# A change to a kernel

A Trainium2 kernel in raw Bass. Each change is traced through the code before it is run; then its result is given, and at the end why.

## The inputs

The reference program's inputs, by name, type and shape:

~~~text
x: float32 [8, 112, 256]
ctx_1024: float32 [8, 375, 256]
g_xattn: float32 [2]
g_ffn: float32 [2]
L0_xattn_Wq: float32 [256, 256]
L0_xattn_Wkv: float32 [256, 512]
L0_xattn_Wp: float32 [256, 256]
L0_xattn_bp: float32 [256]
L0_xattn_ln_g: float32 [16]
L0_xattn_ln_b: float32 [16]
L0_ffn_weight: float32 [256, 256]
L0_ffn_aux_weight1: float32 [256, 256]
L0_ffn_aux_weight2: float32 [256, 256]
L0_ffn_bias: float32 [256]
L1_xattn_Wq1: float32 [256, 512]
L1_xattn_Wk1: float32 [256, 512]
L1_xattn_Wv1: float32 [256, 512]
L1_xattn_Wk2: float32 [256, 512]
L1_xattn_Wv2: float32 [256, 512]
L1_xattn_Wo: float32 [512, 256]
L1_xattn_bo: float32 [256]
L1_ffn_gate_w: float32 [8, 256]
L1_ffn_gate_up_proj: float32 [8, 2048, 256]
L1_ffn_down_proj: float32 [8, 256, 1024]
~~~

## The kernel

This version passes the check below. Parts that the changes do not touch are left out, as marked.

~~~python
import itertools
import numpy as np
import concourse.bass as bass
from concourse import mybir
from contextlib import ExitStack
F = mybir.dt.float32
FR = mybir.dt.float32r
I32 = mybir.dt.int32
U32 = mybir.dt.uint32
ALU = mybir.AluOpType
ACT = mybir.ActivationFunctionType
AX = mybir.AxisListType
NB, NQ, NC, D = 8, 112, 375, 256
H0, H1 = 16, 8
NT = NB * NQ
NE, NI = 8, 1024
KT1 = [(0, 112), (112, 125), (237, 125), (362, 125)]
EPS = 1e-5
NO_ROW = 4096
ROW = D + 2
class Order:
    def __init__(self):
        self.entries, self.ordinal, self.total = [], {}, {}
    def put(self, stage, *i):
        self.total[stage] = self.total.get(stage, 0) + 1
        self.ordinal[(stage, *i)] = self.total[stage]
        self.entries.append((stage, *i))
    def n(self, stage, *i):
        return self.ordinal[(stage, *i)]
class Engine:
    def __init__(self, eng):
        self.eng, self.met = eng, [{}]
    def wait_ge(self, sem, value):
        if self.met[-1].get(sem.name, 0) < value:
            self.eng.wait_ge(sem, value)
            self.met[-1][sem.name] = value
def matmul3(e, out, a, b, start, stop):
    (ah, al), (bh, bl) = a, b
    e.matmul(out, ah, bh, start=start, stop=False)
    e.matmul(out, ah, bl, start=False, stop=False)
    return e.matmul(out, al, bh, start=False, stop=stop)
def f_(ap):
    return ap.bitcast(F)
NPAIR = NB * H1 // 2
LAST_A = 2 * NB - 1
SPLIT_FROM = 2
PAIRED = [(n, f) for n in range(NB, 2 * NB) for f in range(H1 // 2)]
NQUAD = NB * H0 // 4
BANK_USERS = ("xt", "kp", "v", "spk", "spq", "qt2", "ff0", "ff1", "ff2", "k1", "q1", "v1", "obT", "awT", "wo", "f2",
              "rt0", "rt4", "rb")
def emptied_by(stage, *i):
    other = {"rb": "rbc", "obT": "aw", "awT": "aT", "rt0": "rt1", "rt4": "rt5"}
    if stage in ("wo", "f2"):
        return "res", i[0] % NB, 2 if stage == "f2" else 1 if i[0] < NB else 3
    if stage in ("kp", "v"):
        return {"kp": "kq", "v": "vc"}[stage], i[0], i[1]
    return (other.get(stage, stage + "c"), *i)
QUAD = ((-0.75, "S0"), (0.52, "max0"), (3.51, "qt2"), (3.89, "qt2c"), (7.55, "st"), (8.59, "ex"), (10.69, "V0"))
FIRST = ((-30, "stats0", 0), (-29.76, "rs0", 0), (-29, "wq"), (-24.69, "norm", 0, 0), (-25, "gain"),
# ... lines 60 to 69 left out
PREP = ((-37.87, "cs"), (-35.37, "norm", 0), (-32.44, "kp", 1, 0), (-32.74, "xt", 0), (-30.56, "xtc", 0),
# ... lines 71 to 74 left out
VALUES = ((-14.52, "v", 1, 0), (-13.63, "vc", 1), (-0.32, "v", 0, 0), (2.34, "v", 0, 1), (6.34, "vc", 0))
# ... lines 76 to 79 left out
PAIR = ((0.31, "S"), (3.2, "sc"), (9.69, "T"), (13.33, "V"))
PAIR_LAST = ((-1.33, "S"), (4.41, "T"), (9.45, "V"))
# ... lines 82 to 92 left out
TAIL_LAST = ((1.58, "rv"), (4.84, "rb"), (6.92, "rbc"), (8.1, "aT"), (9.72, "wo"), (10.67, "res", 3),
             (12.58, "stats", 3), (13.49, "norm", 3), (14.22, "xt", 3), (14.48, "xtc", 3), (18.76, "rt0"),
             (18.07, "rt1"), (18.88, "rt2"), (19.96, "rt3"), (22.21, "rt4"), (24.61, "rt5"))
SPLIT = ((4.0, 0), (4.72, 1), (6.9, 2), (15.65, 3), (15.74, 4), (22.13, 5))
WARM = {("kp", 0, 1, 0): 36, ("spk", 0, 0): 26, ("spk", 0, 2): 24, ("xt", NB - 1, 3): 18, ("rt4", NB - 1): 26, ("xin", 0): 56}
def attention_order():
    order, timed = Order(), []
    TQ, TP, TL = 5.5, 6.4, 4.4
    T1 = TQ * NQUAD + 4
    def at(time, *entry):
        timed.append((time, len(timed), entry))
# ... lines 104 to 137 left out
def expert_order():
# ... lines 139 to 146 left out
    for c in range(3):
        put("load", 2, c)
    put("xin", 0)
    units = [(x, dc) for x in range(NE) for dc in range(4)]
    for i in range(len(units) + 2):
        if i < len(units):
# ... lines 153 to 156 left out
            if dc == 2 and x + 1 < NE:
                put("xin", x + 1)
                if x + 2 < NE:
                    put("pair", x + 2)
# ... lines 161 to 183 left out
def build(nc, A, out):
    ctx = ExitStack()
    with ctx:
        def sb(name, shape, dt=F):
            return ctx.enter_context(nc.sbuf_tensor(name, shape, dt))
        sems = {}
        def s(name):
            if name not in sems:
                sems[name] = ctx.enter_context(nc.semaphore("s_" + name))
            return sems[name]
        def overlay(size, *groups):
            made = {}
            for group in groups:
                with ExitStack() as own:
                    for name, n, dt in group:
                        made[name] = own.enter_context(nc.sbuf_tensor(name, [128, n], dt))
            sb(groups[0][0][0] + "_all", [128, size])
            return made
        ps = ctx.enter_context(nc.psum_tensor("ps", [128, 8, 512], F))
        ident = sb("ident", [128, 128])
        X = sb("X", [NQ, NB, D])
        XN = sb("XN", [NQ, NB, ROW])
# ... lines 206 to 213 left out
        B = overlay(30720,
# ... lines 215 to 224 left out
        def tile(name, *shape):
            a = B[name][0:shape[0], :]
            if len(shape) == 3:
                a = a.rearrange("p (a b) -> p a b", a=shape[1])
            if len(shape) == 4:
                a = a.rearrange("p (a b c) -> p a b c", a=shape[1], b=shape[2])
            return a
        CT, ZT = tile("CT", 128, 2, 3000), tile("ZT", 128, 4 * ROW)
        KT = [tile(f"KT{i}", 128, 4, 376) for i in range(2)]
        QA, QB = ([tile(f"{n}{i}", 128, 448) for i in range(2)] for n in ("QA", "QB"))
        KN = [tile(f"KN{i}", 125, 4, 512) for i in range(2)]
        kraw = tile("kraw", 125, 2, 512)
        V0 = [tile(f"V0{i}", 125, 3, 512) for i in range(2)]
        KK = [tile(f"KK{i}", 128, 8, 488) for i in range(2)]
        QL = [tile(f"QL{i}", 128, 2, 4, NQ) for i in range(2)]
        VV = [tile(f"VV{i}", 125, 4, 512) for i in range(2)]
        W1 = {n: tile(n, 128, 2, 512) for n in w1n}
        WO = tile("WO", 128, 4, 256)
        WR, WL = [B[f"WR{i}"] for i in range(3)], [B[f"WL{i}"] for i in range(3)]
        WH = [B[f"WH{i}"] for i in range(2)]
        WS, XGf = overlay(3584, [("WS", 3584, F)], [("XGf", 3584, FR)]).values()
        XTf, XTo = overlay(1792, [("XT", 1792, F)], [("XTo", 1536, FR)]).values()
        XT = XTf[:, :].rearrange("p (a b) -> p a b", a=2)
        def cols(o, a, b):
            return WS[:, o:o + a * b].rearrange("p (a b) -> p a b", a=a)
        Wq0, Wkv, Wp = cols(0, 2, 256), cols(512, 2, 512), cols(1536, 2, 256)
        FW = [cols(2048 + 512 * i, 2, 256) for i in range(3)]
        GW = sb("GW", [128, 2, NE])
        bias = sb("bias", [NQ, 3, D])
        PF = sb("P", [128, 5120])
        P = PF[0:NQ, 0:2048].rearrange("p (a b) -> p a b", a=4)
        PT = PF[:, 2048:4736].rearrange("p (a b) -> p a b", a=6)
        PQ = PF[0:125, 1088:5120].rearrange("p (a b) -> p a b", a=3)
# ... lines 258 to 268 left out
        FT, FC = (S2[:, o:o + 512].rearrange("p (a b) -> p a b", a=2) for o in (2048, 2560))
        tt = sb("tt", [NQ, 2, D])
        G, Bt = (S2[0:NQ, i * 256:(i + 1) * 256] for i in range(2))
        CS = [tile(f"CS{i}", 128, 2, 2, 376) for i in range(2)]
# ... lines 273 to 275 left out
        R = {n: sb("r_" + n, [NQ, NB, NE]) for n in ("p", "e1", "o1", "e2", "o2", "p2", "m", "t", "u")}
# ... lines 277 to 284 left out
        tri, ones = sq[0:NQ, 0, 0:NQ], sq[0:NQ, 1, 0:NQ]
        XN2s = [(t[0:NQ, 0:k * ROW].rearrange("p (a b) -> p a b", a=k), k) for t, k in
                ((B["XN2a"], 5), (B["XN2b"], 1), (S2[:, 3072:4096], 2))]
        XN2 = [t[:, i, :] for t, k in XN2s for i in range(k)]
        EX = sb("EX", [128, NE, 3, 2])
        rows_i = sb("rows_i", [128, NE, 3], I32)
        xs = nc.dram_tensor("xs", [NE * NT, ROW], F).ap()
        result = out.rearrange("b q d -> (b q) d")
        def weight(x, t_):
            return EX[:, x, t_, 0:1]
        def result_rows(x, t_):
            return bass.IndirectOffsetOnAxis(ap=rows_i[:, x, t_:t_ + 1], axis=0)
        def scatter_add(e, rows, src):
            return e.indirect_dma_start(result, rows, src, None, bounds_check=NT - 1, oob_is_err=False, compute_op=ALU.add)
        PTf = PF[:, 1536:5120]
        HS = PTf[:, 0:1024]
        SG, H32 = (PTf[:, o:o + 1024].rearrange("p (a b) -> p a b", a=2) for o in (1024, 2048))
        HT = HTf[:, 0:3072].rearrange("p (j v n) -> p j v n", j=3, v=2)
        HTo = (HTf[:, 3072:4096], XTo[:, 0:1024])
        XGT = XGf[:, 0:2048].rearrange("p (j v n) -> p j v n", j=2, v=2)
        XGTo = XTo[:, 1024:1536].rearrange("p (v n) -> p v n", v=2)
        YSo = PTf[:, 3072:3328]
        YS = cols(2048, 4, 256)
        XG = PF[:, 0:1280].rearrange("p (a b) -> p a b", a=5)
# ... lines 309 to 318 left out
        def bank(*entry):
            return 5 + bank_use[entry][0]
        def bank_sem(*entry):
            return s(f"bank{bank_use[entry][0]}")
        def emptied(*entries):
            values = {}
            for entry in entries:
                k, n = bank_use[entry]
                values[k] = max(values.get(k, 0), n)
            return [(s(f"bank{k}"), v) for k, v in values.items()]
        PAIRS = [(0, 1), (2, 3), (4, 7)]
        pair_use = {}
        for entry in moe.entries:
            if entry[0] in ("xin", "up"):
                pair_use[entry] = len(pair_use)
        def pair_done(*entry):
            u = pair_use[entry]
            return s(f"pair{u % 3}"), u // 3 + 1
        def pair(n, f):
            return (n - NB) * (H1 // 2) + f
        def scores_of(n):
            return pair(n, H1 // 2)
        def first_layer_left(w, b):
            w.wait_ge(s("st"), 4 * (NB - 1 + b))
            w.wait_ge(s("av0"), 4 * (NB - 1 + b))
        def split_done(x, c):
            return s("wl"), 6 * x + c + 1
        ONES_SET, PS_SET, ZT_SET, KV_SET, Q_SET, G_SET = 2, 6, 6, 12, 18, 20
        ID_SET, MH_SET, V0_SET, KN1_SET, PAD_SET = 2, 3, 8, 10, 12
        def heads(tile_):
            return tile_.rearrange("p (h d) -> p h d", d=32)
        def keep_warm(e, w, *entry):
            w.wait_ge(s("pool0"), ID_SET)
            for _ in range(WARM.get(entry, 0)):
                e.transpose(ps[:, 0, 0:128], ident[:, :], ident[:, :])
        def context0(e, to, b, j, cs):
            off = j * 125
            for k in range(2):
                if b < SPLIT_FROM:
                    t = e.matmul(to, CT[:, k, b * NC + off:b * NC + off + 125], Wkv[:, k, cs], start=(k == 0),
                                 stop=(k == 1))
                else:
                    t = matmul3(e, to, [CS[b % 2][:, v, k, off:off + 125] for v in range(2)],
                                [W_[:, k, cs] for W_ in Wkvs], k == 0, k == 1)
            return t
        def tensor_attention(e, w):
            def take(*entry):
                k, n = bank_use[entry]
                if n > 1:
                    w.wait_ge(s(f"bank{k}"), n - 1)
                return 5 + k
            for stage, *i in order.entries:
# ... lines 371 to 427 left out
                elif stage == "S0":
                    q, = i
                    b, k = divmod(q, 4)
                    if q >= 2:
                        w.wait_ge(s("ex"), q - 1)
                    if k == 0:
                        for sem_, v in emptied(*(("spk", b, j) for j in range(3)), ("spq", b)):
# ... lines 435 to 460 left out
                elif stage == "V0":
                    q, = i
                    b, k = divmod(q, 4)
                    w.wait_ge(s("ex"), q + 1)
                    if k == 0:
                        if b:
# ... lines 467 to 547 left out
                elif stage == "S":
# ... lines 549 to 551 left out
                    if p == 0:
                        w.wait_ge(s("smax"), NQUAD)
                        w.wait_ge(s("ex"), NQUAD)
                    else:
                        w.wait_ge(s("prob"), 2 * p)
# ... lines 557 to 664 left out
                    t = e.matmul(ps[0:NQ, bk, 8:16], ones[:, :], R["m"][:, b, :], start=True, stop=True)
                    t.then_inc(s("rt4"), 1)
        def tensor_experts(e, w):
            w.wait_ge(s("prob"), 2 * NPAIR)
            w.wait_ge(s("pt_act"), NPAIR)
            w.wait_ge(s("pt_dve"), NPAIR)
            w.wait_ge(s("aT1"), NB)
            for sem_, v in emptied(*bank_use):
                w.wait_ge(sem_, v)
            count = []
            for stage, *i in moe.entries:
                keep_warm(e, w, stage, *i)
                if stage == "xin":
                    x, = i
                    u, j = pair_use[(stage, x)], x % 2
                    bk = PAIRS[u % 3][0]
                    if u >= 3:
                        w.wait_ge(s(f"pair{u % 3}"), u // 3)
                    for t_ in range(2):
                        w.wait_ge(s(f"xg{2 * j + t_}"), 32 * (x // 2 + 1))
                        for k in range(2):
                            t = e.transpose(ps[:, bk, k * 256 + t_ * 128:k * 256 + t_ * 128 + 128],
                                            XG[:, 2 * j + t_, k * 128:(k + 1) * 128], ident[:, :])
                    t.then_inc(s("xin"), 1)
                elif stage == "up":
                    x, dc = i
                    if dc == 2:
                        count.append(count_of(e, w, x))
                    u, j = pair_use[(stage, x, dc)], x % 2
                    if u >= 3:
                        w.wait_ge(s(f"pair{u % 3}"), u // 3)
                    w.wait_ge(*pair_done("xin", x))
                    for part in range(2):
                        for c2 in range(2):
                            for k in range(2):
                                o = k * 2048 + part * 1024 + (2 * dc + c2) * 128
                                w.wait_ge(*split_done(x, o // 1024))
                                t = matmul3(e, ps[:, PAIRS[u % 3][part], c2 * 256:(c2 + 1) * 256],
                                            [WH[x % 2][:, o:o + 128], WL[x % 3][:, o:o + 128]],
                                            [XGT[:, j, v, k * 256:(k + 1) * 256] for v in range(2)], k == 0, k == 1)
                        t.then_inc(s("gate" if part == 0 else "up"), 1)
                elif stage == "down":
                    x, dc = i
                    u = 4 * x + dc
                    w.wait_ge(s("hid"), u + 1)
                    w.wait_ge(*split_done(x, 4 + dc // 2))
                    for t_ in range(2):
                        if dc == 0 and x > 0:
                            w.wait_ge(s(f"yc{t_}"), x)
                        for c2 in range(2):
                            o, wo = c2 * 256 + t_ * 128, 4096 + (2 * dc + c2) * 256
                            t = matmul3(e, ps[:, 5 + t_, 0:256], [HT[:, u % 3, v, o:o + 128] for v in range(2)],
                                        [WH[x % 2][:, wo:wo + 256], WL[x % 3][:, wo:wo + 256]],
                                        dc == 0 and c2 == 0, dc == 3 and c2 == 1)
                        t.then_inc(s("down"), 1)
                elif stage == "over":
                    x, = i
                    with e.If(count[x] > 256):
                        w.met.append(dict(w.met[-1]))
                        pairs_out(w, x)
                        w.wait_ge(s("yc0"), x + 1)
                        w.wait_ge(s("yc1"), x + 1)
                        w.wait_ge(s("xg4"), 32 * (x + 1))
                        tensor_tile(e, w, (WH[x % 2], WL[x % 3]), x)
                        w.met.pop()
                    skipped(e, s("tile_pe"), 6 * x, 6)
                elif stage == "far":
                    count.append(count_of(e, w, NE))
                    with e.If(count[NE] > 384):
                        w.met.append(dict(w.met[-1]))
                        for x in range(NE):
                            with e.If(count[x] > 384):
                                w.met.append(dict(w.met[-1]))
                                pairs_out(w, NE - 1)
                                w.wait_ge(s("yc0"), NE)
                                w.wait_ge(s("yc1"), NE)
                                w.wait_ge(s("far_wl"), 6 * (x + 1))
                                for k in range(4):
                                    w.wait_ge(s("far_x"), 32 * (4 * x + k + 1))
                                    tensor_tile(e, w, (WH[0], WL[0]), NE + 4 * x + k)
                                w.met.pop()
                            skipped(e, s("tile_pe"), 6 * (NE + 4 * x), 24)
                        w.met.pop()
        def counts(e, w):
            return [count_of(e, w, x) for x in range(NE + 1)]
        def count_of(e, w, x):
            w.wait_ge(s("cnt"), 1)
            return e.value_load(cnt[0:1, x:x + 1], min_val=0, max_val=NT)
        def pairs_out(w, x):
            before = [pair_use[q] for q in moe.entries[:moe.entries.index(("over", x))] if q in pair_use]
            for k in range(3):
                w.wait_ge(s(f"pair{k}"), 1 + max(u // 3 for u in before if u % 3 == k))
        def sent_before(w, x, k):
            if k:
                w.wait_ge(s(f"far_y{x}"), 16 * k)
            else:
                w.wait_ge(s("tile_y"), 16 * NE)
                w.wait_ge(s("far_done"), x)
        def skipped(e, sem, before, by):
            with e.Else():
                if before:
                    e.wait_ge(sem, before)
                e.sem_inc(sem, by)
        def tensor_tile(e, w, W, k):
            pe, act, dve = s("tile_pe"), s("tile_act"), s("tile_dve")
            for c in range(2):
                t = e.transpose(ps[:, 5, c * 128:(c + 1) * 128], XG[:, 4, c * 128:(c + 1) * 128], ident[:, :])
            t.then_inc(pe, 1)
            w.wait_ge(dve, 5 * k + 1)
            for q in range(2):
                for part in range(2):
                    for z in range(2):
                        o = z * 2048 + part * 1024 + q * 512
                        t = matmul3(e, ps[:, 2 * q + part, :], [XGTo[:, v, z * 128:(z + 1) * 128] for v in range(2)],
                                    [W_[:, o:o + 512] for W_ in W], z == 0, z == 1)
                t.then_inc(pe, 1)
            for q, bk in ((0, 4), (1, 7)):
                w.wait_ge(dve, 5 * k + 2 + q)
                for c in range(4):
                    t = e.transpose(ps[:, bk, c * 128:(c + 1) * 128], HS[:, (4 * q + c) * 128:(4 * q + c + 1) * 128],
                                    ident[:, :])
                t.then_inc(pe, 1)
            for c in range(8):
                w.wait_ge(dve, 5 * k + 4 + c // 4)
                t = matmul3(e, ps[:, 6, 0:256], [HTo[v][:, c * 128:(c + 1) * 128] for v in range(2)],
                            [W_[:, 4096 + c * 256:4352 + c * 256] for W_ in W], c == 0, c == 7)
            t.then_inc(pe, 1)
            w.wait_ge(act, 6 * k + 6)
        def vector_start(e, w):
            e.memset(KN[0], 0.0).then_inc(s("dve0"), 1)
            w.wait_ge(s("dve0"), 1)
            e.memset(KN[0][:, 0:3, :].rearrange("p t (h d) -> p (t h) d", d=32)[:, :, 16:17], 1.0).then_inc(s("dve0"), 1)
            e.memset(ps[:, 5:8, :], 0.0).then_inc(s("dve0"), 1)
            e.memset(ZT, 0.0).then_inc(s("dve0"), 1)
            e.memset(ps[:, 2:4, :], 0.0).then_inc(s("dve0"), 1)
            w.wait_ge(s("dve0"), 4)
            e.memset(ZT.rearrange("p (a b) -> p a b", b=ROW)[:, :, D + 1:ROW], float(NO_ROW)).then_inc(s("dve0"), 1)
            centre_weights(e, w, Wkv, "in_Wkv", PS_SET)
        def centre_weights(e, w, W, what, at):
            w.wait_ge(s(what), 16)
            for k in range(2):
                h = W[:, k, 0:256].rearrange("p (h d) -> p h d", d=16)
                e.tensor_reduce(S2[:, 960:976], h, AX.X, ALU.add).then_inc(s("dve0"), 1)
                w.wait_ge(s("dve0"), at + 1)
                e.tensor_scalar(S2[:, 976:992], S2[:, 960:976], 1.0 / 16, None, ALU.mult).then_inc(s("dve0"), 1)
                w.wait_ge(s("dve0"), at + 2)
                e.tensor_tensor(h, h, S2[:, 976:992].unsqueeze(2).to_broadcast([128, 16, 16]),
                                ALU.subtract).then_inc(s("dve0"), 1)
                at += 3
            w.wait_ge(s("dve0"), at)
# ... lines 815 to 970 left out
        def context_split(stage, b):
            return b - SPLIT_FROM + 1 if stage == "cs" else NB - SPLIT_FROM + b + 1
        def weights_split(stage, k):
            if stage == "wkv":
                cs = slice(256 * k, 256 * k + 256)
                return Wkv[:, :, cs], Wkvs[0][:, :, cs], Wkvs[1][:, :, cs], k + 1
            return W1["Wv2" if k else "Wk2"], *W2s[k], k + 3
        radd_order = [(x[1], x[2] if x[0] == "res" else 2) for x in order.entries
                      if x[0] == "radd" or x[0] == "res" and x[2] != 2]
        def radd_value(b, r):
            return radd_order.index((b, r)) + 1
        def keys_copy(e, w, b, j):
            w.wait_ge(s("spk"), o_("spk", b, j))
            if b >= 2:
                w.wait_ge(s("sc0"), 4 * (b - 1))
                w.wait_ge(s("st"), 4 * (b - 1))
            dst = KT[b % 2][:, :, j * 125:(j + 1) * 125]
            src = ps[:, bank("spk", b, j), 0:500].rearrange("p (g n) -> p g n", g=4)
            if j == 2:
                t = e.activation(dst, src, ACT.Copy)
            else:
                t = e.tensor_copy(dst, src)
            t.then_inc(bank_sem("spk", b, j), 1)
# ... lines 994 to 1059 left out
        def first_of(e, w, at, src, v, eq, mx, oh):
            w.wait_ge(s("rchain"), at)
            e.tensor_reduce(v, src, AX.X, ALU.max).then_inc(s("rchain"), 1)
            w.wait_ge(s("rchain"), at + 1)
            e.scalar_tensor_tensor(eq, src, v, dec[:, :], ALU.is_equal, ALU.mult).then_inc(s("rchain"), 1)
            w.wait_ge(s("rchain"), at + 2)
            e.tensor_reduce(mx, eq, AX.X, ALU.max).then_inc(s("rchain"), 1)
            w.wait_ge(s("rchain"), at + 3)
            e.tensor_scalar(oh, eq, mx, None, ALU.is_equal).then_inc(s("rchain"), 1)
        def vector_experts(e, w):
# ... lines 1070 to 1079 left out
            for stage, *i in moe.entries:
                if stage == "split":
                    split_low(e, w, *i)
                elif stage == "xin":
                    x, = i
                    u, j = pair_use[(stage, x)], x % 2
                    w.wait_ge(s("xina"), x + 1)
                    e.tensor_tensor(XGT[:, j, 1, :], ps[:, PAIRS[u % 3][0], :], f_(XGT[:, j, 0, :]),
                                    ALU.subtract).then_inc(s(f"pair{u % 3}"), 1)
                elif stage == "up":
                    x, dc = i
                    u, n = pair_use[(stage, x, dc)], 4 * x + dc
                    w.wait_ge(s("up"), n + 1)
                    w.wait_ge(s("silu"), n + 1)
                    e.tensor_tensor(H32[:, n % 2, :], SG[:, n % 2, :], ps[:, PAIRS[u % 3][1], :],
                                    ALU.mult).then_inc(s(f"pair{u % 3}"), 1)
                elif stage == "hid":
                    x, n = i[0], 4 * i[0] + i[1]
                    w.wait_ge(s("hhi"), n + 1)
                    e.tensor_tensor(HT[:, n % 3, 1, :], H32[:, n % 2, :], f_(HT[:, n % 3, 0, :]),
                                    ALU.subtract).then_inc(s("hid"), 1)
                elif stage == "down" and i[1] == 3:
                    x, k = i[0], 2 * (i[0] % 2)
                    w.wait_ge(s("down"), 2 * (4 * x + 3) + 1)
                    if x >= 2:
                        w.wait_ge(s(f"y{k}"), 16 * (x // 2))
                    e.tensor_scalar(YS[:, k, :], ps[:, 5, 0:256], weight(x, 0), None, ALU.mult).then_inc(s("yc0"), 1)
                    if x == NE - 1:
                        w.wait_ge(s("down"), 8 * NE)
                        w.wait_ge(s(f"y{k + 1}"), 16 * (x // 2))
                        e.tensor_scalar(YS[:, k + 1, :], ps[:, 6, 0:256], weight(x, 1), None,
                                        ALU.mult).then_inc(s("yc1"), 1)
                elif stage == "over":
                    x, = i
                    with e.If(count[x] > 256):
                        w.met.append(dict(w.met[-1]))
                        vector_tile(e, w, x)
                        w.met.pop()
                    skipped(e, s("tile_dve"), 5 * x, 5)
                elif stage == "far":
                    with e.If(count[NE] > 384):
                        w.met.append(dict(w.met[-1]))
                        for x in range(NE):
                            with e.If(count[x] > 384):
                                w.met.append(dict(w.met[-1]))
                                for c in range(6):
# ... lines 1126 to 1139 left out
        def vector_tile(e, w, k):
            pe, act, dve = s("tile_pe"), s("tile_act"), s("tile_dve")
            w.wait_ge(act, 6 * k + 1)
            e.tensor_tensor(XGTo[:, 1, :], ps[:, 5, 0:256], f_(XGTo[:, 0, :]), ALU.subtract).then_inc(dve, 1)
            for q in range(2):
                w.wait_ge(pe, 6 * k + 2 + q)
                w.wait_ge(act, 6 * k + 2 + q)
                e.tensor_tensor(HS[:, q * 512:(q + 1) * 512], SG[:, q, :], ps[:, 2 * q + 1, :], ALU.mult).then_inc(dve, 1)
            for q, bk in ((0, 4), (1, 7)):
                o = slice(q * 512, (q + 1) * 512)
                w.wait_ge(act, 6 * k + 4 + q)
                e.tensor_tensor(HTo[1][:, o], ps[:, bk, :], f_(HTo[0][:, o]), ALU.subtract).then_inc(dve, 1)
        def split_low(e, w, x, c):
            cs = slice(c * 1024, (c + 1) * 1024)
            w.wait_ge(s("wh"), 6 * x + c + 1)
            e.tensor_tensor(WL[x % 3][:, cs], WR[x % 3][:, cs], f_(WH[x % 2][:, cs]),
                            ALU.subtract).then_inc(s("wl"), 1)
        def scalar_start(e, w):
            e.dma_start(CT[:, :, 0:375], A["ctxT"].rearrange("(k p) n -> p k n", p=128)[:, :, 0:375]).then_inc(s("in_ct0"), 16)
            e.dma_start(Wq0[:, :, :], A["L0_xattn_Wq"].rearrange("(k p) n -> p k n", p=128)).then_inc(s("in_Wq"), 16)
            e.dma_start(G, A["lng16"].partition_broadcast(NQ)).then_inc(s("in_g"), 16)
            e.dma_start(Bt, A["lnb16"].partition_broadcast(NQ)).then_inc(s("in_bt"), 16)
            e.dma_start(gt[:, 0:2], A["g_xattn"].partition_broadcast(128)).then_inc(s("in_gx"), 16)
            e.dma_start(gt[:, 2:4], A["g_ffn"].partition_broadcast(128)).then_inc(s("in_gf"), 16)
            w.wait_ge(s("in_gx"), 16)
            w.wait_ge(s("in_gf"), 16)
            e.activation(tg[:, :], gt[:, :], ACT.Tanh).then_inc(s("act0"), 1)
        def scalar_attention(e, w):
            for stage, *i in order.entries:
# ... lines 1169 to 1230 left out
                elif stage == "qt2c":
# ... lines 1232 to 1236 left out
                    e.activation(QB[b % 2][:, k * NQ:(k + 1) * NQ], ps[:, bank("qt2", q), 0:NQ],
                                 ACT.Copy).then_inc(bank_sem("qt2", q), 1)
                elif stage == "ex":
                    q, = i
                    w.wait_ge(s("st"), q + 1)
                    if q >= 3:
                        w.wait_ge(s("av0"), q - 2)
                    e.activation(PQ[:, q % 3, :].rearrange("p (g n) -> p g n", g=4), ps[0:125, 0:4, 0:3 * NQ],
                                 ACT.Exp).then_inc(s("ex"), 1)
                elif stage in ("ff0c", "ff1c", "ff2c"):
                    src = stage[:3]
# ... lines 1248 to 1328 left out
        def scalar_experts(e, w):
# ... lines 1330 to 1334 left out
            for stage, *i in moe.entries:
                if stage == "split":
# ... lines 1337 to 1339 left out
                    split_high(e, w, *i)
                elif stage == "xin":
                    x, = i
                    w.wait_ge(s("xin"), x + 1)
                    e.activation(XGT[:, x % 2, 0, :], ps[:, PAIRS[pair_use[(stage, x)] % 3][0], :],
                                 ACT.Copy).then_inc(s("xina"), 1)
                elif stage == "up":
                    x, dc = i
                    n = 4 * x + dc
                    w.wait_ge(s("gate"), n + 1)
                    if n >= 2:
                        w.wait_ge(s("hid"), n - 1)
                    e.activation(SG[:, n % 2, :], ps[:, PAIRS[pair_use[(stage, x, dc)] % 3][0], :],
                                 ACT.Silu).then_inc(s("silu"), 1)
                elif stage == "hid":
                    n = 4 * i[0] + i[1]
                    w.wait_ge(*pair_done("up", *i))
                    if n >= 3:
                        w.wait_ge(s("down"), 2 * (n - 2))
                    e.activation(HT[:, n % 3, 0, :], H32[:, n % 2, :], ACT.Copy).then_inc(s("hhi"), 1)
                elif stage == "down" and i[1] == 3 and i[0] < NE - 1:
                    x, k = i[0], 2 * (i[0] % 2) + 1
                    w.wait_ge(s("down"), 2 * (4 * x + 3) + 2)
                    if x >= 2:
                        w.wait_ge(s(f"y{k}"), 16 * (x // 2))
                    e.activation(YS[:, k, :], ps[:, 6, 0:256], ACT.Copy, scale=weight(x, 1)).then_inc(s("yc1"), 1)
                elif stage == "over":
                    x, = i
                    with e.If(count[x] > 256):
                        w.met.append(dict(w.met[-1]))
                        pairs_out(w, x)
                        if x:
                            w.wait_ge(s("tile_y"), 16 * x)
                        scalar_tile(e, w, x, x)
                        w.met.pop()
                    skipped(e, s("tile_act"), 6 * x, 6)
                elif stage == "far":
                    with e.If(count[NE] > 384):
                        w.met.append(dict(w.met[-1]))
                        for x in range(NE):
                            with e.If(count[x] > 384):
                                w.met.append(dict(w.met[-1]))
                                pairs_out(w, NE - 1)
                                w.wait_ge(s("far_w"), 48 * (x + 1))
                                for c in range(6):
# ... lines 1385 to 1389 left out
                                w.met.pop()
                            with e.Else():
                                e.wait_ge(s("tile_act"), 6 * (NE + 4 * x))
                                e.sem_inc(s("tile_act"), 24)
                                if x:
                                    e.wait_ge(s("far_wh"), 6 * x)
                                e.sem_inc(s("far_wh"), 6)
                        w.met.pop()
        def scalar_tile(e, w, k, x):
            pe, act = s("tile_pe"), s("tile_act")
            w.wait_ge(pe, 6 * k + 1)
            e.activation(XGTo[:, 0, :], ps[:, 5, 0:256], ACT.Copy).then_inc(act, 1)
            for q in range(2):
                w.wait_ge(pe, 6 * k + 2 + q)
                e.activation(SG[:, q, :], ps[:, 2 * q, :], ACT.Silu).then_inc(act, 1)
            for q, bk in ((0, 4), (1, 7)):
                w.wait_ge(pe, 6 * k + 4 + q)
                e.activation(HTo[0][:, q * 512:(q + 1) * 512], ps[:, bk, :], ACT.Copy).then_inc(act, 1)
            w.wait_ge(pe, 6 * k + 6)
            e.activation(YSo, ps[:, 6, 0:256], ACT.Copy, scale=weight(x, 2)).then_inc(act, 1)
        def split_high(e, w, x, c):
            cs = slice(c * 1024, (c + 1) * 1024)
            w.wait_ge(s(f"wg{x % 3}{c // 2}"), 16 * (x // 3 + 1))
            if x >= 2:
                w.wait_ge(s("down"), 8 * (x - 1))
            e.activation(WH[x % 2][:, cs], WR[x % 3][:, cs], ACT.Copy).then_inc(s("wh"), 1)
        def pool_start(e, w):
            e.memset(ident[:, :], 0.0).then_inc(s("pool0"), 1)
            w.wait_ge(s("pool0"), 1)
            e.affine_select(out=ident[:, :], in_=ident[:, :], compare_op=ALU.not_equal, fill=1.0, base=0,
                            pattern=[[-1, 128]], channel_multiplier=1).then_inc(s("pool0"), 1)
            e.memset(mhalf[:, :], -0.5).then_inc(s("pool0"), 1)
            e.memset(YSo, 0.0).then_inc(s("pool0"), 1)
            for k in range(2):
                e.memset(V0[k], 0.0).then_inc(s("pool0"), 1)
                w.wait_ge(s("pool0"), 5 + 2 * k)
                e.memset(V0[k].rearrange("p b (h d) -> p (b h) d", d=32)[:, :, 16:17], 1.0).then_inc(s("pool0"), 1)
            e.memset(KN[1], 0.0).then_inc(s("pool0"), 1)
            w.wait_ge(s("pool0"), 9)
# ... lines 1429 to 1432 left out
        def pool_attention(e, w):
            for stage, *i in order.entries:
# ... lines 1435 to 1468 left out
                elif stage == "rconst":
                    e.iota(ebi[:, 0, :], pattern=[[NT, NE]], base=0, channel_multiplier=0).then_inc(s("rconst"), 1)
                    e.iota(ebi[:, 1, :], pattern=[[-1, NE]], base=NE, channel_multiplier=0).then_inc(s("rconst"), 1)
                    w.wait_ge(s("rconst"), 1)
# ... lines 1473 to 1486 left out
                    w.wait_ge(s("rconst"), 8)
                    e.tensor_copy(XN[:, :, D + 1:ROW], token_i[:, :].unsqueeze(2)).then_inc(s("rconst"), 1)
                    b = 0
                    for to, n in XN2s:
                        e.tensor_copy(to[:, :, D + 1:ROW], token_i[:, b:b + n].unsqueeze(2)).then_inc(s("rconst"), 1)
                        b += n
                elif stage == "sc":
                    p = pair(*i)
                    w.wait_ge(s("rinv"), p + 1)
                    for z in range(2):
                        k = 2 * (p % 2) + z
                        e.tensor_scalar(P[:, k, 0:487], P[:, k, 0:487], rinv[:, k:k + 1], None,
                                        ALU.mult).then_inc(s("psc"), 1)
                elif stage == "rt5":
                    b, = i
                    w.wait_ge(s("norm"), o_("norm", b, 3))
                    w.wait_ge(s("zero"), 16 * 14)
                    w.wait_ge(s("xn2"), b + 1)
                    for z, (i_, rows) in enumerate(((i1, XN[:, b, :]), (i2, XN2[b]))):
                        w.wait_ge(s("rchain"), 24 * b + 21 + 3 * z)
                        e.indirect_dma_start(xs, bass.IndirectOffsetOnAxis(ap=i_[:, b:b + 1], axis=0), rows,
                                             None).then_inc(s("scatter"), 16)
        def rows_of(e, w, x):
            for k in (2 * (x % 2), 2 * (x % 2) + 1):
                w.wait_ge(s(f"xg{k}"), 32 * (x // 2 + 1))
            w.wait_ge(s("xg4"), 32 * (x + 1))
            e.tensor_copy(rows_i[:, x, :], EX[:, x, :, 1]).then_inc(s("rows"), 1)
            w.wait_ge(s("rows"), x + 1)
        def added(w, x):
            w.wait_ge(s("base"), 16 * NB)
            if x >= 0:
                for t_ in range(2):
                    w.wait_ge(s(f"y{2 * (x % 2) + t_}"), 16 * (x // 2 + 1))
                w.wait_ge(s("tile_y"), 16 * (x + 1))
        def pool_experts(e, w):
            for stage, *i in moe.entries:
                if stage == "rows":
                    rows_of(e, w, *i)
                elif stage == "sent":
                    x, = i
                    added(w, x - 1)
                    for t_ in range(2):
                        k = 2 * (x % 2) + t_
                        w.wait_ge(s(f"yc{t_}"), x + 1)
                        scatter_add(e, result_rows(x, t_), YS[:, k, :]).then_inc(s(f"y{k}"), 16)
                elif stage == "oversent":
                    x, = i
# ... lines 1534 to 1538 left out
                elif stage == "far":
                    with e.If(most > 384):
# ... lines 1541 to 1543 left out
                        for x in range(NE):
                            with e.If(count_of(e, w, x) > 384):
                                w.met.append(dict(w.met[-1]))
                                for k in range(4):
                                    n = 4 * x + k
                                    w.wait_ge(s("far_x"), 32 * (n + 1))
                                    e.tensor_copy(rows_i[:, x, 2:3], EX[:, x, 2:3, 1]).then_inc(s("far_rows"), 1)
                                    w.wait_ge(s("far_rows"), n + 1)
                                    w.wait_ge(s("tile_act"), 6 * (NE + n + 1))
# ... lines 1553 to 1563 left out
            def pk(name):
                return A[name].rearrange("(k p) n -> p k n", p=128)
# ... lines 1566 to 1581 left out
        def sync_attention(e, w):
            w.wait_ge(s("dve0"), ZT_SET)
            w.wait_ge(s("sc0"), 8)
            dz = xs.rearrange("(p r) d -> p (r d)", p=128)
            for k in range(14):
                e.dma_start(dz[:, k * 4 * ROW:(k + 1) * 4 * ROW], ZT).then_inc(s("zero"), 16)
            for b in range(NB - 2):
                store_base(e, w, b)
        def store_base(e, w, b):
            w.wait_ge(s("radd"), radd_value(b, 3))
            e.dma_start(out[b], X[:, b, :]).then_inc(s("base"), 16)
        def sync_experts(e, w):
            for stage, *i in moe.entries:
                if stage == "load":
                    x, c = i
                    w.wait_ge(s("v1"), order.total["v1"])
                    if x == 1:
                        w.wait_ge(s("scores"), scores_of(2 * NB - 2))
                        w.wait_ge(s("av"), scores_of(2 * NB - 2))
                    if x == 2:
                        w.wait_ge(s("scores"), scores_of(2 * NB - 1))
                        w.wait_ge(s("wo"), order.total["wo"])
                    if x >= 3:
                        w.wait_ge(s("down"), 8 * (x - 2))
                        w.wait_ge(s("tile_pe"), 6 * (x - 2))
                    src = A["dwnT"][x] if c == 2 else A["gupT"][x, :, c * 2048:(c + 1) * 2048]
                    e.dma_start(WR[x % 3][:, c * 2048:(c + 1) * 2048], src).then_inc(s(f"wg{x % 3}{c}"), 16)
                elif stage == "pair":
                    x, = i
                    w.wait_ge(s("scatter"), 32 * NB)
                    for t_ in range(2):
                        k = 2 * (x % 2) + t_
                        if x >= 2:
                            w.wait_ge(s("xin"), x - 1)
                        row = x * NT + t_ * 128
                        e.dma_start(XG[:, k, :], xs[row:row + 128, 0:D]).then_inc(s(f"xg{k}"), 16)
                        e.dma_start(EX[:, x, t_, :], xs[row:row + 128, D:ROW]).then_inc(s(f"xg{k}"), 16)
                    if x == 1:
                        for b in range(NB - 2, NB):
                            store_base(e, w, b)
                elif stage == "ahead":
                    x, = i
                    if x >= 1:
                        w.wait_ge(s("xg4"), 32 * x)
                        w.wait_ge(s("tile_pe"), 6 * (x - 1) + 1)
                    row = x * NT + 256
                    e.dma_start(XG[:, 4, :], xs[row:row + 128, 0:D]).then_inc(s("xg4"), 16)
                    e.dma_start(EX[:, x, 2, :], xs[row:row + 128, D:ROW]).then_inc(s("xg4"), 16)
                elif stage == "over" and i[0] == 0:
                    count = counts(e, w)
                elif stage == "far":
                    with e.If(count[NE] > 384):
                        w.met.append(dict(w.met[-1]))
                        for x in range(NE):
                            with e.If(count[x] > 384):
                                w.met.append(dict(w.met[-1]))
                                w.wait_ge(s("down"), 8 * NE)
                                w.wait_ge(s("xg4"), 32 * NE)
                                w.wait_ge(s("tile_pe"), 6 * NE)
                                sent_before(w, x, 0)
                                for c in range(3):
                                    src = A["dwnT"][x] if c == 2 else A["gupT"][x, :, c * 2048:(c + 1) * 2048]
                                    e.dma_start(WR[0][:, c * 2048:(c + 1) * 2048], src).then_inc(s("far_w"), 16)
                                for k in range(4):
                                    row = x * NT + 384 + 128 * k
                                    sent_before(w, x, k)
                                    e.dma_start(XG[:, 4, :], xs[row:row + 128, 0:D]).then_inc(s("far_x"), 16)
                                    e.dma_start(EX[:, x, 2, :], xs[row:row + 128, D:ROW]).then_inc(s("far_x"), 16)
                                w.met.pop()
                            with e.Else():
                                if x:
                                    e.wait_ge(s("far_x"), 128 * x)
                                    e.wait_ge(s("far_w"), 48 * x)
                                e.sem_inc(s("far_x"), 128)
                                e.sem_inc(s("far_w"), 48)
                        w.wait_ge(s("far_done"), NE)
                        w.met.pop()
        def sync_end(e, w):
            w.wait_ge(s("base"), 16 * NB)
            for k in range(4):
                w.wait_ge(s(f"y{k}"), 16 * (NE // 2))
            w.wait_ge(s("tile_y"), 16 * NE)
        block = ctx.enter_context(nc.Block())
        @block.sync
        def _(e):
            w = Engine(e)
            sync_start(e, w)
            sync_attention(e, w)
            sync_experts(e, w)
            sync_end(e, w)
        @block.gpsimd
        def _(e):
            w = Engine(e)
            pool_start(e, w)
            pool_attention(e, w)
            pool_experts(e, w)
        @block.scalar
        def _(e):
            w = Engine(e)
            scalar_start(e, w)
            scalar_attention(e, w)
            scalar_experts(e, w)
        @block.vector
        def _(e):
            w = Engine(e)
            vector_start(e, w)
            vector_attention(e, w)
            vector_experts(e, w)
        @block.tensor
        def _(e):
            w = Engine(e)
            tensor_attention(e, w)
            tensor_experts(e, w)
def kernel(**inputs):
# ... lines 1696 to 1701 left out
    host["lng16"] = np.tile(a["L0_xattn_ln_g"], 16)
    host["lnb16"] = np.tile(a["L0_xattn_ln_b"], 16)
# ... lines 1704 to 1708 left out
    for name, v in host.items():
        v = np.ascontiguousarray(v)
        arrays[f"in_{name}"] = v
        args[name] = nc.dram_tensor(f"in_{name}", v.shape, mybir.dt.from_np(v.dtype), kind="ExternalInput").ap()
    out = nc.dram_tensor("out_0", (NB, NQ, D), F, kind="ExternalOutput").ap()
# ... lines 1714 to 1717 left out
~~~

## The check

Each version is built for the chip and then run in the instruction-level simulator with its race detector on. The run must end, and the outputs must be finite and agree with the reference within bounds. A version can fail by a data race, a semaphore race, a deadlock, NaN or inf, wrong values, a read of memory that it has not written, or a refusal by the build. The simulator fills memory that was never written with NaN and refuses most reads of bytes that still belong to an earlier tile.

## Change 1, to the kernel above

~~~diff
--- before.py
+++ after.py
@@ -681,7 +681,7 @@
                     if u >= 3:
                         w.wait_ge(s(f"pair{u % 3}"), u // 3)
                     for t_ in range(2):
-                        w.wait_ge(s(f"xg{2 * j + t_}"), 32 * (x // 2 + 1))
+                        w.wait_ge(s(f"xg{j}"), 16 * (x // 2 + 1))
                         for k in range(2):
                             t = e.transpose(ps[:, bk, k * 256 + t_ * 128:k * 256 + t_ * 128 + 128],
                                             XG[:, 2 * j + t_, k * 128:(k + 1) * 128], ident[:, :])
@@ -724,7 +724,7 @@
                         pairs_out(w, x)
                         w.wait_ge(s("yc0"), x + 1)
                         w.wait_ge(s("yc1"), x + 1)
-                        w.wait_ge(s("xg4"), 32 * (x + 1))
+                        w.wait_ge(s("xg4"), 16 * (x + 1))
                         tensor_tile(e, w, (WH[x % 2], WL[x % 3]), x)
                         w.met.pop()
                     skipped(e, s("tile_pe"), 6 * x, 6)
@@ -1103,6 +1103,7 @@
                     w.wait_ge(s("down"), 2 * (4 * x + 3) + 1)
                     if x >= 2:
                         w.wait_ge(s(f"y{k}"), 16 * (x // 2))
+                    w.wait_ge(s("ex"), 16 * NE)
                     e.tensor_scalar(YS[:, k, :], ps[:, 5, 0:256], weight(x, 0), None, ALU.mult).then_inc(s("yc0"), 1)
                     if x == NE - 1:
                         w.wait_ge(s("down"), 8 * NE)
@@ -1362,6 +1363,7 @@
                     w.wait_ge(s("down"), 2 * (4 * x + 3) + 2)
                     if x >= 2:
                         w.wait_ge(s(f"y{k}"), 16 * (x // 2))
+                    w.wait_ge(s("ex"), 16 * NE)
                     e.activation(YS[:, k, :], ps[:, 6, 0:256], ACT.Copy, scale=weight(x, 1)).then_inc(s("yc1"), 1)
                 elif stage == "over":
                     x, = i
@@ -1406,6 +1408,7 @@
                 w.wait_ge(pe, 6 * k + 4 + q)
                 e.activation(HTo[0][:, q * 512:(q + 1) * 512], ps[:, bk, :], ACT.Copy).then_inc(act, 1)
             w.wait_ge(pe, 6 * k + 6)
+            w.wait_ge(s("ex"), 16 * NE)
             e.activation(YSo, ps[:, 6, 0:256], ACT.Copy, scale=weight(x, 2)).then_inc(act, 1)
         def split_high(e, w, x, c):
             cs = slice(c * 1024, (c + 1) * 1024)
@@ -1507,9 +1510,7 @@
                         e.indirect_dma_start(xs, bass.IndirectOffsetOnAxis(ap=i_[:, b:b + 1], axis=0), rows,
                                              None).then_inc(s("scatter"), 16)
         def rows_of(e, w, x):
-            for k in (2 * (x % 2), 2 * (x % 2) + 1):
-                w.wait_ge(s(f"xg{k}"), 32 * (x // 2 + 1))
-            w.wait_ge(s("xg4"), 32 * (x + 1))
+            w.wait_ge(s("ex"), 16 * NE)
             e.tensor_copy(rows_i[:, x, :], EX[:, x, :, 1]).then_inc(s("rows"), 1)
             w.wait_ge(s("rows"), x + 1)
         def added(w, x):
@@ -1609,24 +1610,24 @@
                 elif stage == "pair":
                     x, = i
                     w.wait_ge(s("scatter"), 32 * NB)
-                    for t_ in range(2):
-                        k = 2 * (x % 2) + t_
-                        if x >= 2:
-                            w.wait_ge(s("xin"), x - 1)
-                        row = x * NT + t_ * 128
-                        e.dma_start(XG[:, k, :], xs[row:row + 128, 0:D]).then_inc(s(f"xg{k}"), 16)
-                        e.dma_start(EX[:, x, t_, :], xs[row:row + 128, D:ROW]).then_inc(s(f"xg{k}"), 16)
+                    j = x % 2
+                    if x >= 2:
+                        w.wait_ge(s("xin"), x - 1)
+                    e.dma_start(XG[:, 2 * j:2 * j + 2, :],
+                                xs[x * NT:x * NT + 256, 0:D].rearrange("(t p) d -> p t d", p=128)).then_inc(s(f"xg{j}"), 16)
                     if x == 1:
+                        for y in range(NE):
+                            e.dma_start(EX[:, y, :, :], xs[y * NT:y * NT + 384, D:ROW].rearrange(
+                                "(t p) d -> p t d", p=128)).then_inc(s("ex"), 16)
                         for b in range(NB - 2, NB):
                             store_base(e, w, b)
                 elif stage == "ahead":
                     x, = i
                     if x >= 1:
-                        w.wait_ge(s("xg4"), 32 * x)
+                        w.wait_ge(s("xg4"), 16 * x)
                         w.wait_ge(s("tile_pe"), 6 * (x - 1) + 1)
                     row = x * NT + 256
                     e.dma_start(XG[:, 4, :], xs[row:row + 128, 0:D]).then_inc(s("xg4"), 16)
-                    e.dma_start(EX[:, x, 2, :], xs[row:row + 128, D:ROW]).then_inc(s("xg4"), 16)
                 elif stage == "over" and i[0] == 0:
                     count = counts(e, w)
                 elif stage == "far":
@@ -1636,7 +1637,7 @@
                             with e.If(count[x] > 384):
                                 w.met.append(dict(w.met[-1]))
                                 w.wait_ge(s("down"), 8 * NE)
-                                w.wait_ge(s("xg4"), 32 * NE)
+                                w.wait_ge(s("xg4"), 16 * NE)
                                 w.wait_ge(s("tile_pe"), 6 * NE)
                                 sent_before(w, x, 0)
                                 for c in range(3):
~~~

### Trace

1. The diff, in order.
- `tensor_experts` "xin": waits on `xg{2j+t_}` at 32 per use become `xg{j}` at 16 per use; the reads of XG slots 2j and 2j+1 stay.
- Tensor "over": `xg4` goes from 32*(x+1) to 16*(x+1).
- `vector_experts` "down", `scalar_experts` "down" and `scalar_tile` each gain `w.wait_ge(s("ex"), 16 * NE)` before a read of `weight(x, t)` in EX.
- `rows_of`: the waits on `xg{k}` and `xg4` go, and one wait `ex` >= 16*NE comes.
- `sync_experts` "pair": one DMA loads XG[:, 2j:2j+2, :]; at x == 1, eight DMAs load EX[:, y, :, :], each `.then_inc(s("ex"), 16)`.
- "ahead": the `xg4` wait becomes 16*x, and the EX DMA goes.
- Sync "far": `xg4` at 16*NE.

2. XG pair load. The destination XG[:, 2j:2j+2, :] is [128, 2, 256]. XG is `PF[:, 0:1280]` split in five, so slots 0..3 are inside it. The source `xs[x*NT : x*NT+256, 0:D]` rearranged "(t p) d -> p t d" is [128, 2, 256] on the DRAM side. SBUF partitions come from dim 0 only, and the last dim is contiguous. Slot 2j+t_ gets rows x*NT + t_*128 onward, as before. Legal and the same bytes.

3. Counts of `xg{j}`. Is there one DMA per use? x=0: xg0 reaches 16, and tensor waits 16*(0+1)=16. x=1: xg1 16. x=2: sync first waits `xin` >= 1, which tensor's last transpose of x=0 raises after its own wait on xg0 at 16; then the DMA brings xg0 to 32, and tensor waits 16*(1+1)=32. x=7: j=1, the wait is 16*4=64, after loads 1, 3, 5, 7. Never two loads in flight on one of these semaphores, and the slot is read out before it is overwritten. That holds. The old names xg2 and xg3 have no printed user left.

4. Counts of `xg4`. One DMA per "ahead". x=0 gives 16. x=1 waits 16*1 and `tile_pe` >= 1, then gives 32. x=7 waits 112 and gives 128. Tensor "over" x waits 16*(x+1); sync "far" waits 128 = 16*8. Each increment is awaited by sync before the next DMA, so no count mixes. Closed.

5. EX load shapes. EX[:, y, :, :] is [128, 3, 2]; the source is xs[y*NT : y*NT+384, 256:258] as [128, 3, 2]. NT is 896, so 384 rows stay inside expert y. Runs are 8 bytes and 384 descriptors are spread over the engines, far from 65,535 per engine. Rows of `xs` were filled by the 14 ZT DMAs and then scattered into; sync waited `scatter` >= 32*8=256 before the "pair" loads, and each scatter waited `zero` at 16*14. Written and ordered.

6. Who else owns the name "ex"? `s(name)` keeps one semaphore per name: `if name not in sems: sems[name] = ...`. So `s("ex")` in the expert phase is the semaphore of the attention phase. There, scalar stage "ex" ends with `ACT.Exp).then_inc(s("ex"), 1)`, for q = 0 .. NQUAD-1. NQUAD = 8*16//4 = 32, and tensor stage "S" at p == 0 has `w.wait_ge(s("ex"), NQUAD)`, which confirms that 32 increments come. No printed line clears it.

7. Values by hand. When sync issues the EX loads at pair 1, the scatters are done and the attention phase has left `ex` at 32. DMA y=0 brings it to 48 when complete, y=1 to 64, y=2 to 80, y=3 to 96, y=4 to 112, y=5 to 128, y=6 to 144, y=7 to 160. The new waits are all `16 * NE` = 128. They need only 96 of the 128 DMA increments. The count was evidently meant for a semaphore starting from zero.

8. Does another condition in `rows_of` restore the missing 32? Pool now has only `w.wait_ge(s("ex"), 16 * NE)` before `e.tensor_copy(rows_i[:, x, :], EX[:, x, :, 1])`. The waits on xg no longer count the EX loads, since those increments come from XG loads. Nothing printed waits for 160. Could the `Engine.met` cache matter? Tensor recorded up to 32 only, and pool, scalar and vector compare 128 to at most that; the wait is emitted but too low.

9. Which increments meet it? Eight DMAs are in flight together on sync's queue. The Trainium skill's DMA page says each participating engine posts its own +1 as its data lands, that completion is not FIFO per issuing engine, and that DMAs in flight sharing one semaphore let a later one's early engines fill an earlier one's count. So 96 can be made of six whole DMAs of any choice, or of parts of all eight. The wait at 128 is met by different increments on different schedules. For rows_of(0) even EX[:, 0] is not proven landed.

10. Middle and last trips. Even if the DMAs completed strictly in order, y=6 and y=7 would be outside the first 128. For x=6 and x=7 the waits on `ex` give the reads `weight(x, 0)`, `weight(x, 1)` and `rows_i` no edge from their loads. In time they would most likely have landed long before, since experts 0..5 run first, so values would probably be right; the wait on `ex` does not prove it all the same.

11. Could the change harm the attention waits on `ex`? Their values are at most 32, and the DMAs start after all scatters, which come after attention. No early release there. Could anything hang? 160 >= 128, so every wait is met. Where "pair", 0 and 1 and the first "rows" stand in `expert_order` is left out; no guess is made.

12. Far part. Sync overwrites EX[:, x, 2, :] there, after `sent_before` waits `tile_y` 16*NE and `down` 8*NE, so expert tiles have used the weights. This closes apart from the weak `ex` edge.

13. Weighing. Shapes, XG counts and `xg4` hold. The shared name `ex` starts at 32, and the wait at 128 out of 160 is ambiguous among eight concurrent DMAs. This is certain by structure on the first such wait that a consumer meets. The unordered EX reads are its consequence and would be the second name for the same fault. The forecast is a semaphore race, with a data race on EX as the alternative.

Verdict before the run: it fails with a semaphore race (chance of passing: 4 in 100).

### Result

The version failed with a semaphore race.

~~~text
SemaphoreRace: Pool (I-926) waits for semaphore $135 s_ex >= 128, which can be met by SP (I-115) (incremented it to 48), SP (I-116) (incremented it to 64), SP (I-117) (incremented it to 80), SP (I-118) (incremented it to 96), SP (I-119) (incremented it to 112), SP (I-120) (incremented it to 128) and also by SP (I-117) (incremented it to 80), SP (I-118) (incremented it to 96), SP (I-119) (incremented it to 112), SP (I-120) (incremented it to 128), SP (I-121) (incremented it to 144), SP (I-122) (incremented it to 160): on hardware the wait may pass after either.
~~~

## Trying a fix

Steps 6, 7 and 9 found this: Pool's wait in `rows_of` for `s_ex` >= 128 starts from attention's 32, so SP I-115 to I-120 or I-117 to I-122 meet it. The EX loads need their own semaphore, starting at 0, where `16 * NE` counts all eight.

~~~diff
--- before.py
+++ after.py
@@ -1104,5 +1104,5 @@
                     if x >= 2:
                         w.wait_ge(s(f"y{k}"), 16 * (x // 2))
-                    w.wait_ge(s("ex"), 16 * NE)
+                    w.wait_ge(s("ex_load"), 16 * NE)
                     e.tensor_scalar(YS[:, k, :], ps[:, 5, 0:256], weight(x, 0), None, ALU.mult).then_inc(s("yc0"), 1)
                     if x == NE - 1:
@@ -1364,5 +1364,5 @@
                     if x >= 2:
                         w.wait_ge(s(f"y{k}"), 16 * (x // 2))
-                    w.wait_ge(s("ex"), 16 * NE)
+                    w.wait_ge(s("ex_load"), 16 * NE)
                     e.activation(YS[:, k, :], ps[:, 6, 0:256], ACT.Copy, scale=weight(x, 1)).then_inc(s("yc1"), 1)
                 elif stage == "over":
@@ -1409,5 +1409,5 @@
                 e.activation(HTo[0][:, q * 512:(q + 1) * 512], ps[:, bk, :], ACT.Copy).then_inc(act, 1)
             w.wait_ge(pe, 6 * k + 6)
-            w.wait_ge(s("ex"), 16 * NE)
+            w.wait_ge(s("ex_load"), 16 * NE)
             e.activation(YSo, ps[:, 6, 0:256], ACT.Copy, scale=weight(x, 2)).then_inc(act, 1)
         def split_high(e, w, x, c):
@@ -1511,5 +1511,5 @@
                                              None).then_inc(s("scatter"), 16)
         def rows_of(e, w, x):
-            w.wait_ge(s("ex"), 16 * NE)
+            w.wait_ge(s("ex_load"), 16 * NE)
             e.tensor_copy(rows_i[:, x, :], EX[:, x, :, 1]).then_inc(s("rows"), 1)
             w.wait_ge(s("rows"), x + 1)
@@ -1619,5 +1619,5 @@
                         for y in range(NE):
                             e.dma_start(EX[:, y, :, :], xs[y * NT:y * NT + 384, D:ROW].rearrange(
-                                "(t p) d -> p t d", p=128)).then_inc(s("ex"), 16)
+                                "(t p) d -> p t d", p=128)).then_inc(s("ex_load"), 16)
                         for b in range(NB - 2, NB):
                             store_base(e, w, b)
~~~

The eight loads raise a semaphore of their own to 128, and all four waits ask for 128, so each needs every increment and every EX load has landed. The attention waits on `ex` see only its 32 increments. One more semaphore is likely paid for by `xg2` and `xg3`, which have no printed user left. A left-out line that still counts `xg` or `xg4` the old way, or a hidden race, is the remaining risk. Chance of passing: 90 in 100.

The patched version failed with a semaphore race.

~~~text
SemaphoreRace: The program ends on core 0 but no engine of the core is ordered after these semaphore increments. Wait for each on core 0 before the program ends (a plain Pool drain also waits for Pool's own DMAs):
  semaphore $133 s_xg4: SP (I-271) (incremented it to 128)
~~~

### A second try, on top of the first

The first fault is gone: the message no longer names `ex`, and another fault that it hid now shows. SP I-271 raises `s_xg4` to 128, and no engine is ordered after that. The value is that of the eighth "ahead" load, 16 * 8. Sync waits `16 * x` before each load, at most 112. Its wait for `16 * NE` stands inside the far branch, and tensor's `16 * (x + 1)` stands inside `e.If(count[x] > 256)`; a run that takes neither leaves the last load unawaited. Before the change, `rows_of` waited `xg4` without a condition; change 1 removed that line. A repair can supply an unconditional wait for 128. `sync_end` already collects the outstanding transfers, and Pool's `rows_of` no longer reads anything that `xg4` guards. The pair loads need none: tensor awaits `xg0` and `xg1` at 64 unconditionally.

~~~diff
--- before.py
+++ after.py
@@ -1659,4 +1659,5 @@
                         w.met.pop()
         def sync_end(e, w):
+            w.wait_ge(s("xg4"), 16 * NE)
             w.wait_ge(s("base"), 16 * NB)
             for k in range(4):
~~~

Exactly eight "ahead" loads bring `xg4` to 128, so the wait is reachable and counts all of them; sync has issued them all by then, so it cannot deadlock. It stands outside every branch, and `met` from the far branch is popped. The patch adds no semaphore or space. What remains is some other ordering that the removed `rows_of` waits gave to a left-out line, though the message lists only `xg4`. Chance of passing: 90 in 100.

The patched version passed the check.

The run confirms both waits' values, although the patched version was not run on a chip. It cures both faults and gives up none of the batched loads. The second try's "before each load" is inexact: `if x >= 1` leaves load 0 without an `xg4` wait. That `xg2` and `xg3` pay for the new semaphore was a guess, marked likely.

## Why change 1 failed

The Trainium skill's DMA page gives the first rule: only the full total proves loads in flight landed. `rows_of`'s old `32 * (x // 2 + 1)` and `32 * (x + 1)` counted XG and EX loads together. The second message gives the other rule: for every DMA's increment, some engine must be ordered after it before the program ends. A chip could be harmed too: EX's readers wait for only 96 of the eight loads' 128 increments, which proves none of the loads landed, although they would usually have landed before the late experts read them (not run).

The trace in hindsight. The forecast was right, by the real cause: steps 6 and 7, the shared name and the 32 left in `ex`; step 9 supplied the completion rule. The values 48 to 160 in step 7 agree with the first message, which also settles step 6's inference that 32 increments come. Three steps fail: 4, 12 and 13. Step 4 says "Closed", and step 13 repeats it for `xg4`, but the second message names the last increment, to 128, which has no printed wait outside an `If` once `rows_of` loses its own; the patched version adds one in `sync_end`. The first try missed it as well. Step 12 says "`sent_before` waits `tile_y` 16*NE and `down` 8*NE". `sent_before` waits `tile_y` and `far_done` at k = 0, else `far_y`; the `down` wait is sync's own line. Step 13's alternative, a data race on EX, was not what either message reported. Step 11 left the positions in `expert_order` open as unprinted, and guessed nothing.

To carry over. When a change adds increments under a semaphore name in a kernel that keeps one semaphore per name, search for that name's earlier increments, and give the new increments a semaphore of their own or, where the semaphore can be shared as `ex` could here, add the earlier total to every new wait. With several DMAs in flight on it, of the waits on that semaphore only one that counts all the increments of those DMAs proves that any one has landed; increments ordered after the wait, or after those that it counts, need not be counted. When a change removes a wait, check that on every path to the end some engine is still ordered after each DMA's increment that it covered.
